# A change to a kernel

A Trainium2 kernel in raw Bass. Each change is traced through the code before it is run; then its result is given, and at the end why.

## The inputs

The reference program's inputs, by name, type and shape:

~~~text
x: float32 [4, 96, 32, 32]
L0_conv_weight: float32 [96, 96, 96]
L0_conv_bias: float32 [96]
L0_conv_mask: float32 [96, 96, 96]
L1_conv_in_proj_w: float32 [384, 96]
L1_conv_conv_w: float32 [192, 1, 3, 3]
L1_conv_conv_b: float32 [192]
L1_conv_x_proj_w: float32 [4, 38, 192]
L1_conv_dt_proj_w: float32 [4, 192, 6]
L1_conv_dt_proj_b: float32 [4, 192]
L1_conv_A_log: float32 [4, 192, 16]
L1_conv_Ds: float32 [4, 192]
L1_conv_ln_g: float32 [192]
L1_conv_ln_b: float32 [192]
L1_conv_c1_w: float32 [384, 192, 1, 1]
L1_conv_c1_b: float32 [384]
L1_conv_bn1_g: float32 [384]
L1_conv_bn1_b: float32 [384]
L1_conv_bn1_m: float32 [384]
L1_conv_bn1_v: float32 [384]
L1_conv_c2_w: float32 [384, 1, 3, 3]
L1_conv_c2_b: float32 [384]
L1_conv_bn2_g: float32 [384]
L1_conv_bn2_b: float32 [384]
L1_conv_bn2_m: float32 [384]
L1_conv_bn2_v: float32 [384]
L1_conv_c3_w: float32 [96, 384, 1, 1]
L1_conv_c3_b: float32 [96]
L1_conv_se1_w: float32 [48, 96]
L1_conv_se1_b: float32 [48]
L1_conv_se2_w: float32 [96, 48]
L1_conv_se2_b: float32 [96]
L2_attn_Wqkv: float32 [96, 288]
L2_attn_bqkv: float32 [288]
L2_attn_Wff: float32 [96, 96]
L2_attn_bff: float32 [96]
L2_ffn_W1: float32 [384, 96]
L2_ffn_b1: float32 [384]
L2_ffn_W2: float32 [96, 384]
L2_ffn_b2: float32 [96]
L3_attn_Wqkv: float32 [96, 288]
L3_attn_bqkv: float32 [288]
L3_attn_Wff: float32 [96, 96]
L3_attn_bff: float32 [96]
L3_ffn_W1: float32 [384, 96]
L3_ffn_b1: float32 [384]
L3_ffn_W2: float32 [96, 384]
L3_ffn_b2: float32 [96]
~~~

## The kernel

This version passes the check below. Parts that the changes do not touch are left out, as marked.

~~~python
from contextlib import ExitStack
import numpy as np
import concourse.bass as bass
from concourse import mybir
ALU = mybir.AluOpType
ACT = mybir.ActivationFunctionType
F32 = mybir.dt.float32
I32 = mybir.dt.int32
BF16 = mybir.dt.bfloat16
F16 = mybir.dt.float16
F8 = mybir.dt.float8e5
AX = mybir.AxisListType.X
NB, C, HW = 4, 96, 32
L = HW * HW
HL = L // 2
PW = HW + 2
E, R, N, K = 192, 6, 16, 4
EB = E - 128
Q = 32
HID = 4 * C
NH, D = 6, C // 6
CH = 128
NCH = L // CH
NT = 6
GN_EPS, LN_EPS, BN_EPS, PHI_EPS = 1e-5, 1e-5, 1e-5, 1e-12
FLAT = 2.0 ** -26
OFF01 = [[(0, [Q + 4 * t + q] * Q) for q in range(4)] for t in range(8)]
OFF2 = [[(q % 2, [2 * Q + 2 * t + q // 2] * Q) for q in range(4)] for t in range(16)]
DIAG = [[[(j, [Q * j + (r + 4 * t + q) % Q for r in range(Q)]) for q in range(4)] for t in range(5)] for j in range(3)]
PAIRS = [(OFF01[t], 0, 1, t) for t in range(8)] + [(OFF2[t], 3, 2, 8 + t) for t in range(16)] \
    + [(DIAG[j][t], j, j, 24 + t) for j in range(3) for t in range(5)]
NPAIR = len(PAIRS)
NSEL = 29
REPLICA = [[0, 0, 0, 0], [1, 1, 1, 1], [2, 2, 2, 2], [0, 1, 0, 1]]
def pair_index():
    c = np.zeros((128, NPAIR), np.int64)
    d = np.zeros((128, NPAIR), np.int64)
    seen = set()
# ... lines 39 to 50 left out
COLS = {}
NCOL = 0
# ... lines 53 to 59 left out
WEIGHTS = [
# ... lines 61 to 69 left out
CONSTS = [
    ("k_sel", (C, NSEL * 128), F32), ("k_rep", (C, 4 * 128), F32), ("k_grp", (C, C), F32), ("k_one", (128, 128), F32),
    ("k_id", (128, 128), F32), ("k_tri", (128, 128), F32), ("k_fold", (128, 64), F32), ("k_head", (C, C), F32),
    ("k_use", (128, 2 * NPAIR), F32),
]
EVENTS = """setup_w setup_dma pair_dma x_in out_dma setup pair_sym pad_zero
 g0_sum g0_mean g0_nm g0_sq g0_var g0_ve g0_rs g0_xn g1_sum g1_mean g1_nm g1_sq g1_var g1_ve g1_rs g1_xn
 pooled rep_mm rep_hi rep_sb rep_split pair_bc pair_pp pair_mm l0_out
 inproj xi_pad z_sb conv xi_sig xi_done xs_pool xs_act proj proj_act proj_dve
 dt_mm dt_x dt_nabs dt_u dt_w dt_t dt_t2 dt_pool dt_v dt_sum dec_max dec_tr flag
 f_tr f_vt f_g f_gm f_h f_hs f_y f_yo path_dve
 s_sel s_bc s_act s_step s_pre s_out setup_act c_rows xb_free
 comb fold ys lm_mean lm_xc lm_sq lm_var lm_rs lm_u c1_mm c1_act c2_dve c2_act c3_mm t3 se1 se1_r se2 se2_e l1_out
 a2_mean a2_xc a2_sq a2_var a2_rs a2_xn kv2 q2 kvs2 vk2 vkm2 m12 m1s2 att2 ao2
 b2_mean b2_xc b2_sq b2_var b2_rs b2_xn up2 up16_2 up8_2 dn2 dn16_2 fo2
 a3_mean a3_xc a3_sq a3_var a3_rs a3_xn kv3 q3 kvs3 vk3 vkm3 m13 m1s3 att3 ao3
 b3_mean b3_xc b3_sq b3_var b3_rs b3_xn up3 up16_3 up8_3 dn3 dn16_3 fo3
 dve_own act_own pool_own""".split()
ACT_OWN, DVE_OWN = 20, 108
SETUP = 16 * (len([n for n, _, _ in WEIGHTS if not n.startswith("pair")]) + len(CONSTS))
def hybrid_kernel(nc, x_dram, out_dram, w, k):
    with ExitStack() as ctx:
        def sb(name, shape, dt=F32):
            return ctx.enter_context(nc.sbuf_tensor(name, shape, dt))
        ev = {n: ctx.enter_context(nc.semaphore(n)) for n in EVENTS}
        pa = ctx.enter_context(nc.psum_tensor("pa", [128, L], F32))
        pb = ctx.enter_context(nc.psum_tensor("pb", [128, L], F32))
        pc = ctx.enter_context(nc.psum_tensor("pc", [128, L], F32))
        px = ctx.enter_context(nc.psum_tensor("px", [128, L], F32))
        ps3 = [pa, pb, pc]
        W = {n: sb(n, [shape[0], shape[1]]) for n, shape, _ in WEIGHTS
             if not n.startswith("pair") and not n.startswith("w_1_") and not n.startswith("w_2_")
             and not n.startswith("b_kv")}
        KC = {n: sb(n, [shape[0], shape[1]], BF16 if n == "k_sel" else dt) for n, shape, dt in CONSTS}
        bkv = {2: sb("bkv2", [128, 4 * C]), 3: sb("bkv3", [128, 4 * C])}
        w1q = {2: sb("w1q2", [C, HID], F8), 3: sb("w1q3", [C, HID], F8)}
        w2q = {2: sb("w2q2", [128, 3 * C], F8), 3: sb("w2q3", [128, 3 * C], F8)}
        wsym = sb("wsym", [128, NPAIR * C])
        cols = W["cols"]
        derived = sb("derived", [128, 64])
        tiny = sb("tiny", [128, 64])
        b8 = sb("b8", [128, 8], F8)
        ssum = sb("ssum", [128, 8])
        flag_f = sb("flag_f", [1, 8])
        flag_i = sb("flag_i", [1, 8], I32)
        x0 = sb("x0", [C, L])
        pad0 = sb("pad0", [C, PW * PW])
        rep = sb("rep", [128, 4 * L])
        pooled = sb("pooled", [C, L])
        split = sb("split", [C, 3 * L], BF16)
        pp = sb("pp", [128, 2 * HL])
        xa = sb("xa", [C, L])
        xb = sb("xb", [C, L])
        z = sb("z", [128, 2 * L])
        V = sb("V", [128, NT * L])
        Y = sb("Y", [128, NT * L])
        T = sb("T", [128, 2 * L])
        TMP = sb("TMP", [128, 9 * L])
        def wait_alone(engine, sem, value):
            with engine.register() as reg:
                engine.reg_mov(reg, value)
                engine.wait_ge(ev["setup"], 1)
                engine.wait_ge(sem, reg)
        def row(buf, i, rows=128):
            return buf[0:rows, i * L:(i + 1) * L]
        def col(name, i=0, rows=128, base=0):
            o = COLS[name] + i
            return cols[base:base + rows, o:o + 1]
        def img(ap):
            return ap.rearrange("p (h w) -> p h w", w=HW)
        def c_dir(d, c):
            return TMP[:, (5 + d) * L + c * CH:(5 + d) * L + (c + 1) * CH]
        def flip_img(ap):
            return ap.rearrange("p (w h) -> p h w", h=HW)
        D_S1, D_B1, D_S2, D_B2, D_DSA, D_DSB, D_NSE2, D_B1Q, D_B2Q, D_EPS, D_SIG, D_AMAX = 0, 3, 6, 9, 12, 13, 14, 15, 21, 23, 24, 25
        D_ONE = 31
        D_TMP = 32
        def dcol(i, rows=128):
            return derived[0:rows, i:i + 1]
        pads1 = TMP[:, 0:2 * PW * PW].rearrange("p (t h w) -> p t h w", t=2, w=PW)
        pads2 = TMP[:, 0:3 * PW * PW].rearrange("p (t h w) -> p t h w", t=3, w=PW)
        PAD3 = 3 * PW * PW
        small = sb("small", [C, 2 * C])
        vk_sb, m1_sb = small[:, 0:C], small[:, C:2 * C]
        x8 = row(V, 2, C).bitcast(F8)[:, 0:L]
        h16 = [row(Y, m).bitcast(F16)[:, 0:L] for m in range(3)]
        hb = [row(V, 3 + m).bitcast(F16)[:, 0:L] for m in range(3)]
# ... lines 157 to 160 left out
        def _(sp):
            for n in W:
                sp.dma_start(W[n][:, :], w[n][:, :]).then_inc(ev["setup_w"], 16)
            for n, _, _ in CONSTS:
                dst = rep[0:C, 0:NSEL * 128] if n == "k_sel" else KC[n][:, :]
                sp.dma_start(dst, k[n][:, :]).then_inc(ev["setup_w"], 16)
            for i in (2, 3):
                sp.dma_start(bkv[i][:, :], w[f"b_kv{i}"].broadcast_to([128, 4 * C])).then_inc(ev["setup_w"], 16)
# ... lines 169 to 171 left out
            for dst, name in ((wsym[:, :], "pair_w"), (V[:, 0:n], "pair_m"), (Y[:, 0:n], "pair_wt"), (TMP[:, 0:n], "pair_mt")):
                sp.dma_start(dst, w[name][:, :]).then_inc(ev["pair_dma"], 16)
            sp.sem_inc(ev["xb_free"], 1)
            with sp.Fori(0, NB) as s:
                sp.dma_start(x0[:, :], x_dram[bass.ds(s, 1), :, :].rearrange("a c l -> (a c) l")).then_inc(ev["x_in"], 16)
                sp.wait_ge(ev["fo3"], s + 1)
                sp.dma_start(out_dram[bass.ds(s, 1), :, :].rearrange("a c l -> (a c) l"), xb[:, :]).then_inc(ev["out_dma"], 16)
                wait_alone(sp, ev["out_dma"], s * 16 + 16)
                sp.sem_inc(ev["xb_free"], 1)
        @block.tensor
        def _(pe):
            mm = nc.tensor.matmul
            def group_norm(g, s):
                pe.wait_ge(ev[g + "_sum"], s + 1)
                mm(px[0:C, 0:1], KC["k_grp"][:, :], tiny[0:C, 0:1], start=True, stop=True).then_inc(ev[g + "_mean"], 1)
                pe.wait_ge(ev[g + "_sq"], s + 1)
                mm(px[0:C, 1:2], KC["k_grp"][:, :], tiny[0:C, 2:3], start=True, stop=True).then_inc(ev[g + "_var"], 1)
            def layer_norm(g, s, x, sq, ready):
                pe.wait_ge(ev[ready], s + 1)
                for h in range(2):
                    last = mm(pa[0:C, h * HL:(h + 1) * HL], KC["k_one"][0:C, 0:C], x[:, h * HL:(h + 1) * HL], start=True, stop=True)
                last.then_inc(ev[g + "_mean"], 1)
                pe.wait_ge(ev[g + "_sq"], s + 1)
                for h in range(2):
                    last = mm(pb[0:C, h * HL:(h + 1) * HL], KC["k_one"][0:C, 0:C], sq[:, h * HL:(h + 1) * HL], start=True, stop=True)
                last.then_inc(ev[g + "_var"], 1)
# ... lines 198 to 224 left out
            def layer1_in(s):
# ... lines 226 to 228 left out
                for i, (dst, m) in enumerate(((pa, 128), (pb, 128), (pc, 128), (px, 64))):
                    for h in range(2):
                        last = mm(dst[0:m, h * HL:(h + 1) * HL], W["w_in"][:, i * 128:i * 128 + m], xn[:, h * HL:(h + 1) * HL],
                                  start=True, stop=True)
                    last.then_inc(ev["inproj"], 1)
                pe.wait_ge(ev["xi_done"], s * 2 + 2)
                xiA, xiB = row(V, 0), row(TMP, 4, EB)
                for t in range(2):
                    for h in range(2):
                        cs = slice(h * HL, (h + 1) * HL)
                        mm(ps3[t][:, cs], W["w_xp"][:, t * 128:(t + 1) * 128], xiA[:, cs], start=True, stop=False)
                        last = mm(ps3[t][:, cs], W["w_xp"][0:EB, 256 + t * 128:256 + (t + 1) * 128], xiB[:, cs],
                                  start=False, stop=True)
                    last.then_inc(ev["proj"], 1)
                pe.wait_ge(ev["proj_act"], s * 4 + 4)
                pe.wait_ge(ev["proj_dve"], s * 4 + 4)
                for j in range(NT):
                    if j >= 3:
                        pe.wait_ge(ev["dt_x"], s * NT + j - 2)
                    p = ps3[j % 3]
                    for h in range(2):
# ... lines 250 to 252 left out
                        else:
                            for b in range(2):
                                d = 2 * (j - K) + b
                                last = mm(p[64 * b:64 * b + 64, cs], W["w_dt"][Q * d:Q * d + Q, 128:E],
                                          T[Q * d:Q * d + Q, cs], start=True, stop=True)
                    last.then_inc(ev["dt_mm"], 1)
                pe.wait_ge(ev["dec_max"], s + 1)
                pe.transpose(pa[0:1, 0:128], tiny[:, 8:9], KC["k_id"][:, :]).then_inc(ev["dec_tr"], 1)
            def flat_scan(s):
                vt = [TMP[:, i * 896:(i + 1) * 896] for i in range(2)]
                gt = [TMP[:, 1792 + i * 512:1792 + (i + 1) * 512] for i in range(2)]
                hs = [TMP[:, 2816 + i * E:2816 + (i + 1) * E] for i in range(2)]
                def turn(c):
                    cs = slice(c * CH, (c + 1) * CH)
                    if c:
                        pe.wait_ge(ev["f_vt"], s * NCH + c)
                    for j in range(NT):
                        pe.transpose(pa[:, j * 128:(j + 1) * 128], V[:, j * L + c * CH:j * L + (c + 1) * CH], KC["k_id"][:, :])
                    pe.transpose(pa[:, 768:896], T[:, cs], KC["k_id"][:, :]).then_inc(ev["f_tr"], 1)
                    if c:
                        pe.wait_ge(ev["f_gm"], s * NCH + c)
                    for d in range(K):
                        last = mm(pb[:, d * 128:(d + 1) * 128], T[:, cs], c_dir(d, c), start=True, stop=True)
                    last.then_inc(ev["f_g"], 1)
                pe.wait_ge(ev["c_rows"], s * 5 + 5)
                turn(0)
                for c in range(NCH):
                    v, g, hb = vt[c % 2], gt[c % 2], hs[(c + 1) % 2]
                    if c + 1 < NCH:
                        turn(c + 1)
                    pe.wait_ge(ev["f_vt"], s * NCH + c + 1)
                    if c:
                        pe.wait_ge(ev["f_hs"], s * NCH + c)
                    for d in range(K):
                        o = HL + 0
                        mm(pb[Q * d:Q * d + Q, o:o + 128], v[:, 768 + Q * d:768 + Q * d + Q], v[:, d * 128:(d + 1) * 128],
                           start=True, stop=True)
                        b0 = (K + d // 2) * 128 + 64 * (d % 2)
                        last = mm(pb[Q * d:Q * d + Q, o + 128:o + E], v[:, 768 + Q * d:768 + Q * d + Q], v[:, b0:b0 + 64],
                                  start=True, stop=True)
                    last.then_inc(ev["f_h"], 1)
                    pe.wait_ge(ev["f_gm"], s * NCH + c + 1)
                    if c:
                        pe.wait_ge(ev["f_yo"], s * NCH + c)
                    for d in range(K):
                        gd = g[:, d * 128:(d + 1) * 128]
                        mm(pc[:, d * 128:(d + 1) * 128], v[:, d * 128:(d + 1) * 128], gd, start=True, stop=(c == 0))
                        if c:
                            mm(pc[:, d * 128:(d + 1) * 128], hb[:, 0:128], c_dir(d, c), start=False, stop=True)
                        j, b = K + d // 2, d % 2
                        dst = pc[64 * b:64 * b + 64, j * 128:(j + 1) * 128]
                        last = mm(dst, v[:, j * 128 + 64 * b:j * 128 + 64 * b + 64], gd, start=True, stop=(c == 0))
                        if c:
                            last = mm(dst, hb[:, 128:E], c_dir(d, c), start=False, stop=True)
                    last.then_inc(ev["f_y"], 1)
            def full_scan(s):
                for j in range(NT):
                    with pe.Fori(0, N) as n:
                        at = s * NT * N + j * N + n
                        pe.wait_ge(ev["s_sel"], at + 1)
                        for i, p in enumerate((pa, pb)):
                            for h in range(2):
                                last = mm(p[:, h * HL:(h + 1) * HL], TMP[:, 7 * L:7 * L + 128],
                                          T[:, i * L + h * HL:i * L + (h + 1) * HL], start=True, stop=True)
                        last.then_inc(ev["s_bc"], 1)
            def layer1_out(s):
                pe.wait_ge(ev["comb"], s + 1)
                for h in range(2):
                    last = mm(pa[0:64, h * HL:(h + 1) * HL], KC["k_fold"][:, :], row(V, 3)[:, h * HL:(h + 1) * HL], start=True, stop=True)
                last.then_inc(ev["fold"], 1)
                pe.wait_ge(ev["ys"], s + 1)
                ones = KC["k_one"]
                for h in range(2):
                    cs = slice(h * HL, (h + 1) * HL)
                    mm(pb[:, cs], ones[:, :], row(V, 2)[:, cs], start=True, stop=False)
                    last = mm(pb[:, cs], ones[0:EB, :], row(V, 4, EB)[:, cs], start=False, stop=True)
                last.then_inc(ev["lm_mean"], 1)
                pe.wait_ge(ev["lm_sq"], s + 1)
                for h in range(2):
                    cs = slice(h * HL, (h + 1) * HL)
                    mm(pc[:, cs], ones[:, :], row(Y, 2)[:, cs], start=True, stop=False)
                    last = mm(pc[:, cs], ones[0:EB, :], row(Y, 3, EB)[:, cs], start=False, stop=True)
                last.then_inc(ev["lm_var"], 1)
                pe.wait_ge(ev["lm_u"], s + 1)
                for m in range(3):
                    for h in range(2):
                        cs = slice(h * HL, (h + 1) * HL)
                        mm(ps3[m][:, cs], W["w_c1"][:, m * 128:(m + 1) * 128], row(V, 0)[:, cs], start=True, stop=False)
                        last = mm(ps3[m][:, cs], W["w_c1"][0:EB, 384 + m * 128:384 + (m + 1) * 128], row(V, 1, EB)[:, cs],
                                  start=False, stop=True)
                    last.then_inc(ev["c1_mm"], 1)
                for m in range(3):
                    pe.wait_ge(ev["c2_act"], s * 3 + m + 1)
                    for h in range(2):
                        last = mm(pa[0:C, h * HL:(h + 1) * HL], W["w_c3"][:, m * C:(m + 1) * C],
                                  row(Y, m)[:, h * HL:(h + 1) * HL], start=(m == 0), stop=(m == 2), skip_group_check=True)
                last.then_inc(ev["c3_mm"], 1)
                pe.wait_ge(ev["t3"], s + 1)
                mm(pb[0:48, 0:1], W["w_se1"][:, :], tiny[0:C, 9:10], start=True, stop=True).then_inc(ev["se1"], 1)
                pe.wait_ge(ev["se1_r"], s + 1)
                mm(pb[0:C, HL:HL + 1], W["w_se2"][:, :], tiny[0:48, 10:11], start=True, stop=True).then_inc(ev["se2"], 1)
            def attention(i, s, x, ready):
                g = f"a{i}"
# ... lines 356 to 369 left out
                pe.wait_ge(ev[f"vkm{i}"], s + 1)
                mm(pb[0:C, 0:C], vk_sb, W[f"w_ff{i}"][:, :], start=True, stop=True).then_inc(ev[f"m1{i}"], 1)
                pe.wait_ge(ev[f"m1s{i}"], s + 1)
                for h in range(2):
# ... lines 374 to 392 left out
            with pe.Fori(0, NB) as s:
                layer0(s)
                layer1_in(s)
                wait_alone(pe, ev["flag"], s + 1)
                flat = pe.value_load(flag_i[0:1, 0:1], min_val=0, max_val=1)
                with pe.If(flat):
# ... lines 399 to 410 left out
        def _(act):
            fn = nc.scalar.activation
            own = Chain(act, ev["act_own"], ACT_OWN, wait_alone)
            def group_norm(g, s, x, junk):
                act.wait_ge(ev[g + "_nm"], s + 1)
                fn(junk, x, ACT.Square, bias=tiny[0:C, 1:2], accum_out=tiny[0:C, 2:3]).then_inc(ev[g + "_sq"], 1)
                act.wait_ge(ev[g + "_ve"], s + 1)
                own(fn(tiny[0:C, 4:5], tiny[0:C, 3:4], ACT.Ln), s)
                fn(tiny[0:C, 4:5], tiny[0:C, 4:5], ACT.Exp, scale=-0.5).then_inc(ev[g + "_rs"], 1)
            def inverse_root(g, s, rows, var, scale):
                act.wait_ge(ev[g + "_var"], s + 1)
                own(fn(row(Y, 4, rows), var, ACT.Ln, scale=scale, bias=dcol(D_EPS, rows)), s)
                own(fn(row(Y, 4, rows), row(Y, 4, rows), ACT.Exp, scale=-0.5), s)
                fn(row(Y, 5, rows), row(Y, 4, rows), ACT.Square).then_inc(ev[g + "_rs"], 1)
            def layer_norm(g, s):
                act.wait_ge(ev[g + "_xc"], s + 1)
                fn(row(V, 1, C), row(V, 0, C), ACT.Square).then_inc(ev[g + "_sq"], 1)
                inverse_root(g, s, C, pb[0:C, :], -1.0)
            def layer0(s):
                act.wait_ge(ev["x_in"], s * 16 + 16)
                group_norm("g0", s, x0[:, :], pooled[:, :])
                for j in range(4):
                    act.wait_ge(ev["rep_mm"], s * 4 + j + 1)
                    fn(row(rep, j), px[:, :], ACT.Copy).then_inc(ev["rep_sb"], 1)
                    if j < 3:
                        act.wait_ge(ev["rep_sb"], s * 4 + j + 1)
                        fn(split[:, j * L:(j + 1) * L], rep[0:C, j * L:(j + 1) * L], ACT.Copy).then_inc(ev["rep_hi"], 1)
            def layer1_in(s):
                group_norm("g1", s, xa[:, :], row(TMP, 7, C))
                act.wait_ge(ev["pad_zero"], s * 2 + 1)
                for i, p in enumerate((pa, pb)):
                    act.wait_ge(ev["inproj"], s * 4 + i + 1)
                    fn(pads1[:, i, 1:1 + HW, 1:1 + HW], img(p[:, :]), ACT.Copy).then_inc(ev["xi_pad"], 1)
                act.wait_ge(ev["inproj"], s * 4 + 4)
                fn(row(z, 0), pc[:, :], ACT.Copy).then_inc(ev["z_sb"], 1)
                fn(row(z, 1, EB), px[0:EB, :], ACT.Copy).then_inc(ev["z_sb"], 1)
                for i in range(2):
                    act.wait_ge(ev["conv"], s * 2 + i + 1)
                    fn(row(TMP, 6 + i), row(TMP, 3 + 2 * i), ACT.Sigmoid, bias=col("conv_b", i)).then_inc(ev["xi_sig"], 1)
                act.wait_ge(ev["xi_done"], s * 2 + 2)
                lo, hi = TMP[0:64, 4 * L:5 * L], TMP[64:128, 4 * L:5 * L]
                fn(V[0:64, 4 * L:5 * L], lo, ACT.Copy).then_inc(ev["xs_act"], 1)
                fn(V[64:128, 4 * L:5 * L], hi[:, ::-1], ACT.Copy).then_inc(ev["xs_act"], 1)
                fn(flip_img(V[0:64, 5 * L:6 * L]), img(lo), ACT.Copy).then_inc(ev["xs_act"], 1)
                fn(flip_img(V[64:128, 5 * L:6 * L])[:, ::-1, ::-1], img(hi), ACT.Copy).then_inc(ev["xs_act"], 1)
                for d in range(K):
                    act.wait_ge(ev["proj"], s * 2 + 1)
                    to_order(fn_copy, T[Q * d:Q * d + Q, 0:L], pa[Q * d:Q * d + Q, :], d).then_inc(ev["proj_act"], 1)
                for j in range(NT):
                    act.wait_ge(ev["dt_mm"], s * NT + j + 1)
                    if j >= 2:
                        act.wait_ge(ev["dt_t2"], s * NT + j - 1)
                    fn(row(TMP, j % 2), ps3[j % 3][:, :], ACT.Identity, bias=col("dt_b", j)).then_inc(ev["dt_x"], 1)
                    act.wait_ge(ev["dt_nabs"], s * NT + j + 1)
                    own(fn(row(TMP, 2 + j % 2), row(TMP, 2 + j % 2), ACT.Exp), s)
                    fn(row(Y, j), row(TMP, 2 + j % 2), ACT.Ln, bias=one_col).then_inc(ev["dt_u"], 1)
                    if j:
                        sum_dt(j - 1, s)
                sum_dt(NT - 1, s)
            def sum_dt(j, s):
                act.wait_ge(ev["dt_pool"], s * NT + j + 1)
                if j:
                    act.wait_ge(ev["dt_sum"], s * NT + j)
                fn(row(TMP, 7), row(Y, j), ACT.Copy, accum_out=ssum[:, j:j + 1]).then_inc(ev["dt_sum"], 1)
            def fn_copy(out, in_):
                return fn(out, in_, ACT.Copy)
            def flat_scan(s):
                def out(c):
                    act.wait_ge(ev["f_y"], s * NCH + c + 1)
                    fn(Y[:, :].rearrange("p (j l) -> p j l", j=NT)[:, :, c * CH:(c + 1) * CH],
                       pc[:, 0:NT * CH].rearrange("p (j l) -> p j l", j=NT), ACT.Copy).then_inc(ev["f_yo"], 1)
                for c in range(NCH):
                    act.wait_ge(ev["f_tr"], s * NCH + c + 1)
                    if c >= 2:
                        act.wait_ge(ev["f_y"], s * NCH + c - 1)
                    fn(TMP[:, (c % 2) * 896:(c % 2 + 1) * 896], pa[:, 0:896], ACT.Copy).then_inc(ev["f_vt"], 1)
                    if c:
                        out(c - 1)
                out(NCH - 1)
            def full_scan(s):
                for j in range(NT):
                    with act.Fori(0, N) as n:
                        at = s * NT * N + j * N + n
                        act.wait_ge(ev["s_sel"], at + 1)
                        fn(row(TMP, 1), row(Y, j), ACT.Exp, scale=tiny[:, 12:13])
                        fn(row(TMP, 2), row(TMP, 0), ACT.Sigmoid, scale=tiny[:, 12:13], bias=dcol(D_SIG)).then_inc(ev["s_act"], 1)
            def layer1_out(s):
                act.wait_ge(ev["lm_xc"], s + 1)
                fn(row(Y, 2), row(Y, 0), ACT.Square)
                fn(row(Y, 3, EB), row(Y, 1, EB), ACT.Square).then_inc(ev["lm_sq"], 1)
                inverse_root("lm", s, 128, pc[:, :], -C / E)
                act.wait_ge(ev["pad_zero"], s * 2 + 2)
                for m in range(3):
                    act.wait_ge(ev["c1_mm"], s * 3 + m + 1)
                    fn(pads2[:, m, 1:1 + HW, 1:1 + HW], img(ps3[m][:, :]), ACT.Relu, scale=dcol(D_S1 + m), bias=dcol(D_B1 + m)) \
                        .then_inc(ev["c1_act"], 1)
                for m in range(3):
                    act.wait_ge(ev["c2_dve"], s * 3 + m + 1)
                    fn(row(Y, m), row(TMP, 4 + m), ACT.Relu, scale=dcol(D_S2 + m), bias=dcol(D_B2 + m)).then_inc(ev["c2_act"], 1)
                act.wait_ge(ev["c3_mm"], s + 1)
                fn(row(V, 2, C), pa[0:C, :], ACT.Identity, bias=col("c3_b", 0, C), accum_out=tiny[0:C, 9:10]).then_inc(ev["t3"], 1)
                act.wait_ge(ev["se1"], s + 1)
                fn(tiny[0:48, 10:11], pb[0:48, 0:1], ACT.Relu, scale=1.0 / L, bias=col("se1_b", 0, 48)).then_inc(ev["se1_r"], 1)
                act.wait_ge(ev["se2"], s + 1)
                fn(tiny[0:C, 11:12], pb[0:C, HL:HL + 1], ACT.Exp, scale=-1.0, bias=dcol(D_NSE2, C)).then_inc(ev["se2_e"], 1)
            def attention(i, s):
                layer_norm(f"a{i}", s)
                act.wait_ge(ev[f"q{i}"], s + 1)
                own(fn(row(V, 3, C), pc[0:C, :], ACT.Identity, bias=col(f"bq{i}", 0, C)), s)
                act.wait_ge(ev[f"m1{i}"], s + 1)
                fn(m1_sb, pb[0:C, 0:C], ACT.Copy).then_inc(ev[f"m1s{i}"], 1)
            def feed_forward(i, s):
                layer_norm(f"b{i}", s)
                for m in range(3):
                    act.wait_ge(ev[f"up{i}"], s * 3 + m + 1)
                    fn(h16[m], ps3[m][:, :], ACT.Copy).then_inc(ev[f"up16_{i}"], 1)
                act.wait_ge(ev[f"dn{i}"], s + 1)
                fn(y16, pa[0:C, :], ACT.Copy).then_inc(ev[f"dn16_{i}"], 1)
            one_col = dcol(D_ONE)
            act.wait_ge(ev["setup_dma"], 1)
            own.k0(fn(derived[:, D_TMP + 6:D_TMP + 12], derived[:, D_TMP:D_TMP + 6], ACT.Ln))
            fn(derived[:, D_TMP + 6:D_TMP + 12], derived[:, D_TMP + 6:D_TMP + 12], ACT.Exp, scale=-0.5).then_inc(ev["setup_act"], 1)
            act.wait_ge(ev["setup"], 1)
            with act.Fori(0, NB) as s:
                own.start()
                layer0(s)
                layer1_in(s)
                wait_alone(act, ev["flag"], s + 1)
                flat = act.value_load(flag_i[0:1, 0:1], min_val=0, max_val=1)
                with act.If(flat):
# ... lines 541 to 552 left out
        def _(dve):
            v = nc.vector
            own = Chain(dve, ev["dve_own"], DVE_OWN, wait_alone)
            mul, add, sub = ALU.mult, ALU.add, ALU.subtract
            def newton(g, s, out, first, square, value):
                own(v.tensor_tensor(square, square, value, mul), s)
                own(v.tensor_scalar(square, square, -0.5, 1.5, mul, add), s)
                own(v.tensor_tensor(out, first, square, mul), s)
# ... lines 561 to 573 left out
            def layer_norm(g, s, x, out):
# ... lines 575 to 581 left out
                if out.dtype == F8:
                    v.tensor_tensor(out, row(V, 0, C), sq, mul, saturate=False).then_inc(ev[g + "_xn"], 1)
                else:
                    v.tensor_tensor(out, row(V, 0, C), sq, mul).then_inc(ev[g + "_xn"], 1)
# ... lines 586 to 619 left out
            def depthwise(s, acc, pad, w, done):
                for t in range(9):
                    src = pad[:, t // 3:t // 3 + HW, t % 3:t % 3 + HW]
                    if t == 0:
                        ins = v.tensor_scalar(img(acc), src, col(*w(t)), None, mul)
                    else:
                        ins = v.scalar_tensor_tensor(img(acc), src, col(*w(t)), img(acc), mul, add)
                    if t < 8:
                        own(ins, s)
                ins.then_inc(ev[done], 1)
            def layer1_in(s):
# ... lines 631 to 634 left out
                for i in range(2):
                    dve.wait_ge(ev["xi_sig"], s * 2 + i + 1)
                    v.scalar_tensor_tensor(row(V, 0) if i == 0 else row(TMP, 4), row(TMP, 3 + 2 * i), col("conv_b", i),
                                           row(TMP, 6 + i), add, mul).then_inc(ev["xi_done"], 1)
                dve.wait_ge(ev["proj"], s * 2 + 2)
                for d in range(K):
                    to_order(v.tensor_copy, T[Q * d:Q * d + Q, L:2 * L], pb[Q * d:Q * d + Q, :], d).then_inc(ev["proj_dve"], 1)
                for j in range(NT + 1):
                    if j < NT:
                        x, u, t = row(TMP, j % 2), row(TMP, 2 + j % 2), row(TMP, 5 + j % 2)
                        dve.wait_ge(ev["dt_x"], s * NT + j + 1)
                        v.scalar_tensor_tensor(u, x, -1.0, x, mul, ALU.min).then_inc(ev["dt_nabs"], 1)
                        dve.wait_ge(ev["dt_u"], s * NT + j + 1)
                        if j >= 2:
                            dve.wait_ge(ev["dt_pool"], s * NT + j - 1)
                        own(v.tensor_scalar(t, u, 1.0, -1.0, add, add), s)
                        own(v.tensor_tensor(t, u, t, sub), s)
                        v.scalar_tensor_tensor(t, x, 0.0, t, ALU.max, add).then_inc(ev["dt_t2"], 1)
                    if j:
                        dve.wait_ge(ev["dt_pool"], s * NT + j)
                        if j == 1:
                            dve.wait_ge(ev["xs_pool"], s * 3 + 3)
                            dve.wait_ge(ev["proj"], s * 2 + 2)
                            dve.wait_ge(ev["xs_act"], s * 4 + 4)
                        v.tensor_tensor(row(V, j - 1), row(V, j - 1), row(Y, j - 1), mul).then_inc(ev["dt_v"], 1)
                dve.wait_ge(ev["dt_sum"], s * NT + NT)
                own(v.tensor_tensor(ssum[:, 0:NT], ssum[:, 0:NT], derived[:, D_AMAX:D_AMAX + NT], mul), s)
                v.reduce_max(tiny[:, 8:9], ssum[:, 0:NT], AX).then_inc(ev["dec_max"], 1)
                dve.wait_ge(ev["dec_tr"], s + 1)
                own(v.reduce_max(flag_f[0:1, 0:1], pa[0:1, 0:128], AX), s)
                own(v.tensor_scalar(flag_f[0:1, 1:2], flag_f[0:1, 0:1], FLAT, None, ALU.is_lt), s)
                v.tensor_copy(flag_i[0:1, 0:1], flag_f[0:1, 1:2]).then_inc(ev["flag"], 1)
            def flat_scan(s):
                tri = KC["k_tri"]
                mask = tri[:, :].rearrange("p (a l) -> p a l", a=1).broadcast_to([128, K, 128])
                hs = [TMP[:, 2816 + i * E:2816 + (i + 1) * E] for i in range(2)]
                for c in range(NCH):
                    g = TMP[:, 1792 + (c % 2) * 512:1792 + (c % 2 + 1) * 512]
                    dve.wait_ge(ev["f_g"], s * NCH + c + 1)
                    if c >= 2:
                        dve.wait_ge(ev["f_y"], s * NCH + c - 1)
                    v.tensor_tensor(g.rearrange("p (a l) -> p a l", a=K), pb[:, 0:HL].rearrange("p (a l) -> p a l", a=K), mask, mul) \
                        .then_inc(ev["f_gm"], 1)
                    dve.wait_ge(ev["f_h"], s * NCH + c + 1)
                    if c:
                        dve.wait_ge(ev["f_hs"], s * NCH + c)
                        if c >= 2:
                            dve.wait_ge(ev["f_y"], s * NCH + c)
                        v.tensor_tensor(hs[c % 2], hs[(c + 1) % 2], pb[:, HL:HL + E], add).then_inc(ev["f_hs"], 1)
                    else:
                        v.tensor_copy(hs[0], pb[:, HL:HL + E]).then_inc(ev["f_hs"], 1)
            def full_scan(s):
                S, a, q, g, h, acc = (row(TMP, i) for i in range(6))
                ident = KC["k_id"]
                dve.wait_ge(ev["c_rows"], s * 5 + 5)
                for j in range(NT):
                    pre = (s * NT + j) * 3
                    v.memset(row(TMP, 6), 0.0).then_inc(ev["s_pre"], 1)
                    v.memset(acc, 0.0).then_inc(ev["s_pre"], 1)
                    dve.wait_ge(ev["s_pre"], pre + 2)
                    v.tensor_tensor_scan(S, row(Y, j), row(TMP, 6), 0.0, add, add).then_inc(ev["s_pre"], 1)
                    wait_alone(dve, ev["s_pre"], pre + 3)
                    with dve.Fori(0, N) as n:
                        at = s * NT * N + j * N + n
                        for b in range(2):
                            d = j if j < K else 2 * (j - K) + b
                            v.tensor_copy(TMP[:, 7 * L + 64 * b:7 * L + 64 * b + 64],
                                          ident[:, bass.ds(n + Q * d, 1)].broadcast_to([128, 64]))
                        v.tensor_scalar(tiny[:, 12:13], cols[:, bass.ds(n + (COLS["A_log"] + j * N), 1)], -1.0, None, mul) \
                            .then_inc(ev["s_sel"], 1)
                        dve.wait_ge(ev["s_act"], at + 1)
                        v.tensor_tensor(g, row(V, j), q, mul).then_inc(ev["s_step"], 1)
                        dve.wait_ge(ev["s_step"], at * 5 + 1)
                        dve.wait_ge(ev["s_bc"], at + 1)
                        v.tensor_tensor(g, g, pa[:, :], mul).then_inc(ev["s_step"], 1)
                        dve.wait_ge(ev["s_step"], at * 5 + 2)
                        v.tensor_tensor_scan(h, a, g, 0.0, mul, add).then_inc(ev["s_step"], 1)
                        dve.wait_ge(ev["s_step"], at * 5 + 3)
                        v.tensor_tensor(h, h, pb[:, :], mul).then_inc(ev["s_step"], 1)
                        dve.wait_ge(ev["s_step"], at * 5 + 4)
                        v.tensor_tensor(acc, acc, h, add).then_inc(ev["s_step"], 1)
                        dve.wait_ge(ev["s_step"], at * 5 + 5)
                    v.tensor_copy(row(Y, j), acc).then_inc(ev["s_out"], 1)
                    dve.wait_ge(ev["s_out"], s * NT + j + 1)
            def layer1_out(s):
                dve.wait_ge(ev["f_yo"], s * NCH + NCH)
                dve.wait_ge(ev["s_out"], s * NT + NT)
                y = [row(Y, j) for j in range(NT)]
                t1, t2, ysA, tB, ysB = (row(V, i) for i in range(5))
                own(v.tensor_tensor(t1, y[0], y[1][:, ::-1], add), s)
                own(v.tensor_tensor(img(t2), flip_img(y[2]), flip_img(y[3])[:, ::-1, ::-1], add), s)
                v.tensor_tensor(img(tB[0:64, :]), img(y[4][0:64, :]), flip_img(y[5][0:64, :]), add)
                v.tensor_tensor(img(tB[64:128, :]), img(y[4][64:128, :])[:, ::-1, ::-1], flip_img(y[5][64:128, :])[:, ::-1, ::-1], add) \
                    .then_inc(ev["comb"], 1)
                v.scalar_tensor_tensor(ysA, t1, dcol(D_DSA), t2, add, add)
                dve.wait_ge(ev["fold"], s + 1)
                v.tensor_scalar(ysB[0:EB, :], pa[0:EB, :], dcol(D_DSB, EB), None, add).then_inc(ev["ys"], 1)
                dve.wait_ge(ev["ys"], s + 1)
                xcA, xcB = row(Y, 0), row(Y, 1, EB)
                dve.wait_ge(ev["lm_mean"], s + 1)
                own(v.scalar_tensor_tensor(xcA, pb[:, :], C / E, ysA, mul, add), s)
                v.scalar_tensor_tensor(xcB, pb[0:EB, :], C / E, ysB[0:EB, :], mul, add).then_inc(ev["lm_xc"], 1)
                dve.wait_ge(ev["lm_rs"], s + 1)
                rs, sq = row(Y, 4), row(Y, 5)
                own(v.tensor_scalar(t1, pc[:, :], -C / E, LN_EPS, mul, add), s)
                newton("lm", s, sq, rs, sq, t1)
                own(v.scalar_tensor_tensor(xcA, xcA, col("ln_g", 0), sq, mul, mul), s)
                own(v.scalar_tensor_tensor(xcB, xcB, col("ln_g", 1, EB), sq[0:EB, :], mul, mul), s)
                dve.wait_ge(ev["z_sb"], s * 2 + 2)
                v.scalar_tensor_tensor(row(V, 0), xcA, col("ln_b", 0), row(z, 0), add, mul)
                v.scalar_tensor_tensor(row(V, 1, EB), xcB, col("ln_b", 1, EB), row(z, 1, EB), add, mul).then_inc(ev["lm_u"], 1)
                for m in range(3):
                    dve.wait_ge(ev["c1_act"], s * 3 + m + 1)
                    depthwise(s, row(TMP, 4 + m), pads2[:, m], lambda t, m=m: ("c2_w", 9 * m + t), "c2_dve")
                dve.wait_ge(ev["se2_e"], s + 1)
                own(v.tensor_scalar(tiny[0:C, 11:12], tiny[0:C, 11:12], 1.0, None, add), s)
                own(v.reciprocal(tiny[0:C, 11:12], tiny[0:C, 11:12]), s)
                own(v.tensor_scalar(tiny[0:C, 11:12], tiny[0:C, 11:12], 1.0, None, add), s)
                dve.wait_ge(ev["xb_free"], s + 1)
                v.scalar_tensor_tensor(xb[:, :], row(V, 2, C), tiny[0:C, 11:12], xa[:, :], mul, add).then_inc(ev["l1_out"], 1)
                dve.wait_ge(ev["l1_out"], s + 1)
            def attention(i, s):
# ... lines 757 to 765 left out
                dve.wait_ge(ev[f"att{i}"], s + 1)
                v.scalar_tensor_tensor(xa[:, :], pc[0:C, :], col(f"bff{i}", 0, C), xb[:, :], add, add).then_inc(ev[f"ao{i}"], 1)
                dve.wait_ge(ev[f"ao{i}"], s + 1)
            def feed_forward(i, s):
                layer_norm(f"b{i}", s, xa[:, :], x8)
                for m in range(3):
                    dve.wait_ge(ev[f"up16_{i}"], s * 3 + m + 1)
                    own(v.tensor_scalar(hb[m], h16[m], dcol(D_B1Q + 3 * (i - 2) + m), 0.0, add, ALU.max), s, True)
                    v.tensor_copy(h8[m], hb[m], saturate=False).then_inc(ev[f"up8_{i}"], 1)
                dve.wait_ge(ev[f"dn16_{i}"], s + 1)
                own(v.tensor_scalar(yb16, y16, dcol(D_B2Q + i - 2, C), None, add), s)
                v.tensor_tensor(xb[:, :], xa[:, :], yb16, add).then_inc(ev[f"fo{i}"], 1)
                dve.wait_ge(ev[f"fo{i}"], s + 1)
            dve.wait_ge(ev["setup_w"], SETUP)
# ... lines 780 to 793 left out
                def three(n):
                    return cols[:, COLS[n]:COLS[n] + 3]
# ... lines 796 to 825 left out
            with dve.Fori(0, NB) as s:
                own.start()
                layer0(s)
                layer1_in(s)
                wait_alone(dve, ev["flag"], s + 1)
                flat = dve.value_load(flag_i[0:1, 0:1], min_val=0, max_val=1)
                with dve.If(flat):
# ... lines 833 to 843 left out
                    attention(i, s)
                    feed_forward(i, s)
                own.end()
        @block.gpsimd
        def _(pool):
            g = nc.gpsimd
            pool.wait_ge(ev["setup"], 1)
            with pool.Fori(0, NB) as s:
                g.memset(TMP[:, 0:2 * PW * PW], 0.0).then_inc(ev["pad_zero"], 1)
                wait_alone(pool, ev["xi_done"], s * 2 + 1)
                src = row(V, 0)
                g.tensor_copy(row(V, 1), src[:, ::-1]).then_inc(ev["xs_pool"], 1)
                g.tensor_copy(flip_img(row(V, 2)), img(src)).then_inc(ev["xs_pool"], 1)
                g.tensor_copy(flip_img(row(V, 3))[:, ::-1, ::-1], img(src)).then_inc(ev["xs_pool"], 1)
                for j in range(NT):
                    pool.wait_ge(ev["dt_t2"], s * NT + j + 1)
                    g.tensor_tensor(row(Y, j), row(Y, j), row(TMP, 5 + j % 2), ALU.add).then_inc(ev["dt_pool"], 1)
                wait_alone(pool, ev["dt_sum"], s * NT + NT)
                g.memset(TMP[:, 5 * L:9 * L], 0.0).then_inc(ev["c_rows"], 1)
                wait_alone(pool, ev["c_rows"], s * 5 + 1)
                for d in range(K):
                    r = slice(Q * d, Q * d + Q)
                    g.tensor_copy(TMP[r, (5 + d) * L:(6 + d) * L], T[r, L:2 * L]).then_inc(ev["c_rows"], 1)
                wait_alone(pool, ev["comb"], s + 1)
                g.memset(TMP[:, 0:PAD3], 0.0).then_inc(ev["pad_zero"], 1)
                wait_alone(pool, ev["c2_act"], s * 3 + 3)
class Chain:
    def __init__(self, engine, sem, per, wait_alone):
        self.engine, self.sem, self.per, self.wait_alone, self.k, self.base = engine, sem, per, wait_alone, 0, 0
    def k0(self, ins):
        ins.then_inc(self.sem, 1)
        self.base += 1
        self.engine.wait_ge(self.sem, self.base)
    def start(self):
        self.k = 0
    def __call__(self, ins, s, alone=False):
        ins.then_inc(self.sem, 1)
        self.k += 1
        wait = self.wait_alone if alone else type(self.engine).wait_ge
        wait(self.engine, self.sem, s * self.per + (self.base + self.k))
    def end(self):
        assert self.k == self.per, (self.k, self.per)
def to_order(copy, out, src, d):
    if d == 0:
        return copy(out, src)
    if d == 1:
        return copy(out, src[:, ::-1])
    dst = out.rearrange("p (w h) -> p h w", h=HW)
    return copy(dst if d == 2 else dst[:, ::-1, ::-1], src.rearrange("p (h w) -> p h w", w=HW))
def build(nc):
    x = nc.dram_tensor("x_dram", (NB, C, L), F32, kind="ExternalInput").ap()
    w = {n: nc.dram_tensor(n + "_dram", shape, dt, kind="ExternalInput").ap() for n, shape, dt in WEIGHTS}
    k = {n: nc.dram_tensor(n + "_dram", shape, dt, kind="ExternalInput").ap() for n, shape, dt in CONSTS}
    out = nc.dram_tensor("out_dram", (NB, C, L), F32, kind="ExternalOutput").ap()
    hybrid_kernel(nc, x, out, w, k)
def constants():
# ... lines 900 to 911 left out
    return {
# ... lines 913 to 918 left out
        "k_fold": np.tile(np.eye(64, dtype=f), (2, 1)),
# ... lines 920 to 922 left out
def layout(i):
# ... lines 924 to 926 left out
    def put(name, a, at=0, base=0):
        a = np.asarray(a, f).reshape(a.shape[0], -1)
        o = COLS[name] + at
        cols[base:base + a.shape[0], o:o + a.shape[1]] = a
    def put_ab(name, a, n=1):
        put(name, a[:128])
        for b in (0, 64):
            put(name, a[128:], n, b)
    def put_m(name, a, n=1):
        for m in range(3):
            put(name, a[128 * m:128 * (m + 1)], n * m)
# ... lines 938 to 960 left out
    for l in (2, 3):
# ... lines 962 to 967 left out
        out[f"b_kv{l}"] = np.tile(i[f"L{l}_attn_bqkv"][C:], 2)[None]
# ... lines 969 to 994 left out
def kernel(**inputs):
    import concourse.bacc as bacc
    from concourse.bass_utils import run_bass_kernel_spmd
    inputs = {n: np.asarray(a) for n, a in inputs.items()}
    nc = bacc.Bacc("TRN2", target_bir_lowering=False, num_devices=1)
    build(nc)
    arrays = {"x": inputs["x"].reshape(NB, C, L), **layout(inputs), **constants()}
    arrays = {n + "_dram": np.ascontiguousarray(a) for n, a in arrays.items()}
    r = run_bass_kernel_spmd(nc, [arrays], core_ids=[0])
    return r.results[0]["out_dram"].reshape(NB, C, HW, HW)
~~~

## The check

Each version is built for the chip and then run in the instruction-level simulator with its race detector on. The run must end, and the outputs must be finite and agree with the reference within bounds. A version can fail by a data race, a semaphore race, a deadlock, NaN or inf, wrong values, a read of memory that it has not written, or a refusal by the build. The simulator fills memory that was never written with NaN and refuses most reads of bytes that still belong to an earlier tile. The race detector takes semaphore waits and drains, with what follows from them, as order. Queue order serves between TensorE's matmuls and transposes, except in the row-tile case below; on another engine it does not order a compute instruction's write after an earlier compute instruction's read, whatever the distance. It also counts as data races, when nothing orders them, two engines on one PSUM bank and 32-partition quadrant, reads included; two matmuls from different row tiles of one tiling mode into one bank and quadrant; and two Pool instructions in which different Q7 cores both read or both write the same 16 partitions, the cores being counted from each operand's start partition. A wait on an engine's compute instruction covers its earlier compute instructions. Most reads of SBUF or PSUM bytes last written under another tensor's name are refused, padding included.

## Change 1, to the kernel above

~~~diff
--- before.py
+++ after.py
@@ -23,6 +23,7 @@
 NCH = L // CH
 NT = 6
 GN_EPS, LN_EPS, BN_EPS, PHI_EPS = 1e-5, 1e-5, 1e-5, 1e-12
+LOG_EXP = "natural_log_exp_and_others"
 FLAT = 2.0 ** -26
 OFF01 = [[(0, [Q + 4 * t + q] * Q) for q in range(4)] for t in range(8)]
 OFF2 = [[(q % 2, [2 * Q + 2 * t + q // 2] * Q) for q in range(4)] for t in range(16)]
@@ -76,7 +77,7 @@
  g0_sum g0_mean g0_nm g0_sq g0_var g0_ve g0_rs g0_xn g1_sum g1_mean g1_nm g1_sq g1_var g1_ve g1_rs g1_xn
  pooled rep_mm rep_hi rep_sb rep_split pair_bc pair_pp pair_mm l0_out
  inproj xi_pad z_sb conv xi_sig xi_done xs_pool xs_act proj proj_act proj_dve
- dt_mm dt_x dt_nabs dt_u dt_w dt_t dt_t2 dt_pool dt_v dt_sum dec_max dec_tr flag
+ dt_mm dt_x dt_nabs dt_u dt_w dt_t dt_t2 dt_pool dt_v dec_max dec_tr flag
  f_tr f_vt f_g f_gm f_h f_hs f_y f_yo path_dve
  s_sel s_bc s_act s_step s_pre s_out setup_act c_rows xb_free
  comb fold ys lm_mean lm_xc lm_sq lm_var lm_rs lm_u c1_mm c1_act c2_dve c2_act c3_mm t3 se1 se1_r se2 se2_e l1_out
@@ -85,7 +86,7 @@
  a3_mean a3_xc a3_sq a3_var a3_rs a3_xn kv3 q3 kvs3 vk3 vkm3 m13 m1s3 att3 ao3
  b3_mean b3_xc b3_sq b3_var b3_rs b3_xn up3 up16_3 up8_3 dn3 dn16_3 fo3
  dve_own act_own pool_own""".split()
-ACT_OWN, DVE_OWN = 20, 108
+ACT_OWN, DVE_OWN = 20, 109
 SETUP = 16 * (len([n for n, _, _ in WEIGHTS if not n.startswith("pair")]) + len(CONSTS))
 def hybrid_kernel(nc, x_dram, out_dram, w, k):
     with ExitStack() as ctx:
@@ -109,7 +110,7 @@
         derived = sb("derived", [128, 64])
         tiny = sb("tiny", [128, 64])
         b8 = sb("b8", [128, 8], F8)
-        ssum = sb("ssum", [128, 8])
+        ssum = sb("ssum", [128, 16])
         flag_f = sb("flag_f", [1, 8])
         flag_i = sb("flag_i", [1, 8], I32)
         x0 = sb("x0", [C, L])
@@ -138,7 +139,8 @@
         def img(ap):
             return ap.rearrange("p (h w) -> p h w", w=HW)
         def c_dir(d, c):
-            return TMP[:, (5 + d) * L + c * CH:(5 + d) * L + (c + 1) * CH]
+            return c_rows[d][:, c * CH:(c + 1) * CH]
+        c_rows = [xb, row(TMP, 4), row(TMP, 7), row(TMP, 8)]
         def flip_img(ap):
             return ap.rearrange("p (w h) -> p h w", h=HW)
         D_S1, D_B1, D_S2, D_B2, D_DSA, D_DSB, D_NSE2, D_B1Q, D_B2Q, D_EPS, D_SIG, D_AMAX = 0, 3, 6, 9, 12, 13, 14, 15, 21, 23, 24, 25
@@ -272,9 +274,9 @@
                     if c:
                         pe.wait_ge(ev["f_gm"], s * NCH + c)
                     for d in range(K):
-                        last = mm(pb[:, d * 128:(d + 1) * 128], T[:, cs], c_dir(d, c), start=True, stop=True)
+                        last = mm(pb[:, d * 128:(d + 1) * 128], T[0:(128 if d else C), cs], c_dir(d, c), start=True, stop=True)
                     last.then_inc(ev["f_g"], 1)
-                pe.wait_ge(ev["c_rows"], s * 5 + 5)
+                pe.wait_ge(ev["c_rows"], s * 8 + 8)
                 turn(0)
                 for c in range(NCH):
                     v, g, hb = vt[c % 2], gt[c % 2], hs[(c + 1) % 2]
@@ -298,12 +300,12 @@
                         gd = g[:, d * 128:(d + 1) * 128]
                         mm(pc[:, d * 128:(d + 1) * 128], v[:, d * 128:(d + 1) * 128], gd, start=True, stop=(c == 0))
                         if c:
-                            mm(pc[:, d * 128:(d + 1) * 128], hb[:, 0:128], c_dir(d, c), start=False, stop=True)
+                            mm(pc[:, d * 128:(d + 1) * 128], hb[0:(128 if d else C), 0:128], c_dir(d, c), start=False, stop=True)
                         j, b = K + d // 2, d % 2
                         dst = pc[64 * b:64 * b + 64, j * 128:(j + 1) * 128]
                         last = mm(dst, v[:, j * 128 + 64 * b:j * 128 + 64 * b + 64], gd, start=True, stop=(c == 0))
                         if c:
-                            last = mm(dst, hb[:, 128:E], c_dir(d, c), start=False, stop=True)
+                            last = mm(dst, hb[0:(128 if d else C), 128:E], c_dir(d, c), start=False, stop=True)
                     last.then_inc(ev["f_y"], 1)
             def full_scan(s):
                 for j in range(NT):
@@ -447,6 +449,7 @@
                 for i in range(2):
                     act.wait_ge(ev["conv"], s * 2 + i + 1)
                     fn(row(TMP, 6 + i), row(TMP, 3 + 2 * i), ACT.Sigmoid, bias=col("conv_b", i)).then_inc(ev["xi_sig"], 1)
+                nc.scalar.preload_act_table_set(LOG_EXP)
                 act.wait_ge(ev["xi_done"], s * 2 + 2)
                 lo, hi = TMP[0:64, 4 * L:5 * L], TMP[64:128, 4 * L:5 * L]
                 fn(V[0:64, 4 * L:5 * L], lo, ACT.Copy).then_inc(ev["xs_act"], 1)
@@ -456,22 +459,18 @@
                 for d in range(K):
                     act.wait_ge(ev["proj"], s * 2 + 1)
                     to_order(fn_copy, T[Q * d:Q * d + Q, 0:L], pa[Q * d:Q * d + Q, :], d).then_inc(ev["proj_act"], 1)
+                dt_in(0, s)
                 for j in range(NT):
-                    act.wait_ge(ev["dt_mm"], s * NT + j + 1)
-                    if j >= 2:
-                        act.wait_ge(ev["dt_t2"], s * NT + j - 1)
-                    fn(row(TMP, j % 2), ps3[j % 3][:, :], ACT.Identity, bias=col("dt_b", j)).then_inc(ev["dt_x"], 1)
+                    if j + 1 < NT:
+                        dt_in(j + 1, s)
                     act.wait_ge(ev["dt_nabs"], s * NT + j + 1)
                     own(fn(row(TMP, 2 + j % 2), row(TMP, 2 + j % 2), ACT.Exp), s)
-                    fn(row(Y, j), row(TMP, 2 + j % 2), ACT.Ln, bias=one_col).then_inc(ev["dt_u"], 1)
-                    if j:
-                        sum_dt(j - 1, s)
-                sum_dt(NT - 1, s)
-            def sum_dt(j, s):
-                act.wait_ge(ev["dt_pool"], s * NT + j + 1)
-                if j:
-                    act.wait_ge(ev["dt_sum"], s * NT + j)
-                fn(row(TMP, 7), row(Y, j), ACT.Copy, accum_out=ssum[:, j:j + 1]).then_inc(ev["dt_sum"], 1)
+                    fn(row(Y, j), row(TMP, 2 + j % 2), ACT.Ln, bias=one_col, accum_out=ssum[:, j:j + 1]).then_inc(ev["dt_u"], 1)
+            def dt_in(j, s):
+                act.wait_ge(ev["dt_mm"], s * NT + j + 1)
+                if j >= 2:
+                    act.wait_ge(ev["dt_t2"], s * NT + j - 1)
+                fn(row(TMP, j % 2), ps3[j % 3][:, :], ACT.Identity, bias=col("dt_b", j)).then_inc(ev["dt_x"], 1)
             def fn_copy(out, in_):
                 return fn(out, in_, ACT.Copy)
             def flat_scan(s):
@@ -494,6 +493,7 @@
                         act.wait_ge(ev["s_sel"], at + 1)
                         fn(row(TMP, 1), row(Y, j), ACT.Exp, scale=tiny[:, 12:13])
                         fn(row(TMP, 2), row(TMP, 0), ACT.Sigmoid, scale=tiny[:, 12:13], bias=dcol(D_SIG)).then_inc(ev["s_act"], 1)
+                nc.scalar.preload_act_table_set(LOG_EXP)
             def layer1_out(s):
                 act.wait_ge(ev["lm_xc"], s + 1)
                 fn(row(Y, 2), row(Y, 0), ACT.Square)
@@ -528,6 +528,7 @@
                 fn(y16, pa[0:C, :], ACT.Copy).then_inc(ev[f"dn16_{i}"], 1)
             one_col = dcol(D_ONE)
             act.wait_ge(ev["setup_dma"], 1)
+            nc.scalar.preload_act_table_set(LOG_EXP)
             own.k0(fn(derived[:, D_TMP + 6:D_TMP + 12], derived[:, D_TMP:D_TMP + 6], ACT.Ln))
             fn(derived[:, D_TMP + 6:D_TMP + 12], derived[:, D_TMP + 6:D_TMP + 12], ACT.Exp, scale=-0.5).then_inc(ev["setup_act"], 1)
             act.wait_ge(ev["setup"], 1)
@@ -649,7 +650,7 @@
                             dve.wait_ge(ev["dt_pool"], s * NT + j - 1)
                         own(v.tensor_scalar(t, u, 1.0, -1.0, add, add), s)
                         own(v.tensor_tensor(t, u, t, sub), s)
-                        v.scalar_tensor_tensor(t, x, 0.0, t, ALU.max, add).then_inc(ev["dt_t2"], 1)
+                        v.scalar_tensor_tensor(t, x, 0.0, t, ALU.max, add, accum_out=ssum[:, 6 + j:7 + j]).then_inc(ev["dt_t2"], 1)
                     if j:
                         dve.wait_ge(ev["dt_pool"], s * NT + j)
                         if j == 1:
@@ -657,7 +658,8 @@
                             dve.wait_ge(ev["proj"], s * 2 + 2)
                             dve.wait_ge(ev["xs_act"], s * 4 + 4)
                         v.tensor_tensor(row(V, j - 1), row(V, j - 1), row(Y, j - 1), mul).then_inc(ev["dt_v"], 1)
-                dve.wait_ge(ev["dt_sum"], s * NT + NT)
+                dve.wait_ge(ev["dt_t2"], s * NT + NT)
+                own(v.tensor_tensor(ssum[:, 0:NT], ssum[:, 0:NT], ssum[:, NT:2 * NT], add), s)
                 own(v.tensor_tensor(ssum[:, 0:NT], ssum[:, 0:NT], derived[:, D_AMAX:D_AMAX + NT], mul), s)
                 v.reduce_max(tiny[:, 8:9], ssum[:, 0:NT], AX).then_inc(ev["dec_max"], 1)
                 dve.wait_ge(ev["dec_tr"], s + 1)
@@ -686,7 +688,7 @@
             def full_scan(s):
                 S, a, q, g, h, acc = (row(TMP, i) for i in range(6))
                 ident = KC["k_id"]
-                dve.wait_ge(ev["c_rows"], s * 5 + 5)
+                dve.wait_ge(ev["c_rows"], s * 8 + 8)
                 for j in range(NT):
                     pre = (s * NT + j) * 3
                     v.memset(row(TMP, 6), 0.0).then_inc(ev["s_pre"], 1)
@@ -850,20 +852,29 @@
             pool.wait_ge(ev["setup"], 1)
             with pool.Fori(0, NB) as s:
                 g.memset(TMP[:, 0:2 * PW * PW], 0.0).then_inc(ev["pad_zero"], 1)
+                wait_alone(pool, ev["inproj"], s * 4 + 4)
+                g.memset(c_rows[3], 0.0).then_inc(ev["c_rows"], 1)
+                wait_alone(pool, ev["xb_free"], s + 1)
+                g.memset(c_rows[0][:, :], 0.0).then_inc(ev["c_rows"], 1)
                 wait_alone(pool, ev["xi_done"], s * 2 + 1)
                 src = row(V, 0)
                 g.tensor_copy(row(V, 1), src[:, ::-1]).then_inc(ev["xs_pool"], 1)
                 g.tensor_copy(flip_img(row(V, 2)), img(src)).then_inc(ev["xs_pool"], 1)
                 g.tensor_copy(flip_img(row(V, 3))[:, ::-1, ::-1], img(src)).then_inc(ev["xs_pool"], 1)
+                wait_alone(pool, ev["xi_done"], s * 2 + 2)
+                g.memset(c_rows[2], 0.0).then_inc(ev["c_rows"], 1)
+                wait_alone(pool, ev["xs_act"], s * 4 + 4)
+                wait_alone(pool, ev["proj"], s * 2 + 2)
+                g.memset(c_rows[1], 0.0).then_inc(ev["c_rows"], 1)
+                wait_alone(pool, ev["proj_dve"], s * 4 + 4)
+                wait_alone(pool, ev["c_rows"], s * 8 + 4)
+                for d in range(K):
+                    r = slice(Q * d, Q * d + Q)
+                    g.tensor_copy(c_rows[d][r, :], T[r, L:2 * L]).then_inc(ev["c_rows"], 1)
+                wait_alone(pool, ev["c_rows"], s * 8 + 8)
                 for j in range(NT):
                     pool.wait_ge(ev["dt_t2"], s * NT + j + 1)
                     g.tensor_tensor(row(Y, j), row(Y, j), row(TMP, 5 + j % 2), ALU.add).then_inc(ev["dt_pool"], 1)
-                wait_alone(pool, ev["dt_sum"], s * NT + NT)
-                g.memset(TMP[:, 5 * L:9 * L], 0.0).then_inc(ev["c_rows"], 1)
-                wait_alone(pool, ev["c_rows"], s * 5 + 1)
-                for d in range(K):
-                    r = slice(Q * d, Q * d + Q)
-                    g.tensor_copy(TMP[r, (5 + d) * L:(6 + d) * L], T[r, L:2 * L]).then_inc(ev["c_rows"], 1)
                 wait_alone(pool, ev["comb"], s + 1)
                 g.memset(TMP[:, 0:PAD3], 0.0).then_inc(ev["pad_zero"], 1)
                 wait_alone(pool, ev["c2_act"], s * 3 + 3)
~~~

### Trace

1. The diff in order.
- New `LOG_EXP` name; event `dt_sum` removed; `DVE_OWN` 108 to 109; `ssum` 8 to 16 columns.
- `c_dir` now reads `c_rows = [xb, row(TMP, 4), row(TMP, 7), row(TMP, 8)]` instead of TMP rows 5 to 8.
- PE: direction 0 contracts over C = 96 partitions of T, hs and xb; `c_rows` waits become `s * 8 + 8`.
- ACT: three `preload_act_table_set`; `dt_in(j + 1)` is issued ahead of Exp/Ln of j; Ln gains `accum_out=ssum[:, j:j + 1]`; `sum_dt` is gone.
- DVE: `dt_t2` instruction gains `accum_out=ssum[:, 6 + j:7 + j]`; one added `own` add; `full_scan` waits 8.
- Pool: four separate memsets and four copies move ahead of the dt loop.

2. Counts. Per sample Pool posts `c_rows` four times for memsets and four for copies. For s=0 the internal wait is 4 and the final 8; for s=1, 12 and 16; for s=3, 28 and 32. Only Pool increments it, and both consumers use `s * 8 + 8`. DVE gains one `own`, matching 109. ACT keeps its one `own` per j, the removed `sum_dt` held none, so 20 stands. No printed line still waits on `dt_sum`.

3. Can the look-ahead on ACT deadlock? `dt_in(0)` needs `dt_mm` 1. At j=0, `dt_in(1)` needs `dt_mm` 2 and no `dt_t2`. At j=1, `dt_in(2)` waits `dt_t2` >= 1, which DVE posts after `dt_u` 1, issued by ACT in trip 0. At j=4, `dt_in(5)` waits `dt_t2` >= 4, needing `dt_u` 4 from trip 3. PE's j=5 waits `dt_x` >= 3. DVE reaches its t2 of index 3 after `dt_pool` 2 and, from the multiply of trip 3, `dt_pool` 3; Pool posts those from `dt_t2` 1 to 3. Every `dt_t2` wait of ACT's look-ahead points to an earlier trip.

4. Does the look-ahead overwrite something live? `dt_in(j + 1)` writes TMP row (j+1)%2, last read by DVE for index j-1; `dt_t2` >= j says that index has finished. Rows 0 and 1 held `pads1`; both convs ended before `xi_sig`, and this lies after `xi_done`. In PSUM, PE refills `ps3[j % 3]` after `dt_x` j-2, the evacuation of index j-3. The u rows 2 and 3 are rewritten by DVE only after its own `dt_u` wait for index j-2 and an `own` wait covering its reading of u.

5. Pool's moved waits. It first posts `pad_zero`, so ACT is released. `inproj` 4 comes from PE without Pool. `xb_free` for s=0 is met by `sp.sem_inc(ev["xb_free"], 1)`; for s=1 SP posts 2 after the store of sample 0, which needs only `fo3` of sample 0. `xi_done`, `xs_act`, `proj` and `proj_dve` all come from engines that have not yet needed `xs_pool` or `dt_pool`: DVE issues the four `proj_dve` copies before its dt loop, and its `xs_pool` wait is later, at j=1. No cycle forms.

6. Is xb free when Pool clears it? Earlier readers are attention, DVE and the store. `fo3` precedes the store and `wait_alone(sp, ev["out_dma"], s * 16 + 16)` precedes the increment. Pool waits `s + 1`. Afterwards PE reads xb in `c_dir(0, c)`; DVE next writes it after `f_yo` at NCH, which follows `f_y`, hence those reads. On the full branch DVE has passed `c_rows` 8. The left-out layer0 lines cannot be checked for use of xb; none printed touches it there.

7. TMP row 4. It holds xiB until ACT's four copies and PE's projections have read it; the memset follows `xs_act` 4 and `proj` 2, the second `proj` covering both t. Flat scan's scratch ends at 2816 + 2*192 = 3200, under 4096, so row 4 survives. Full scan's h is row 4, but that branch waits for 8 and does not read `c_rows`. `pads2` ends at 3468, also below; `row(TMP, 4 + m)` is written after the scan.

8. Rows 7 and 8. Row 7 carries the sigmoid output for i=1, read by DVE before `xi_done` 2; Pool waits for exactly that. The g1 Square junk precedes it through the norm chain. Row 8 has no printed user before the scan. Rows 5 and 6, now the t rows only, collide with neither.

9. Pool neighbours. A copy at `r = 32d..32d+31` counts its cores from partition 32d, so its core 0 writes 32 to 47 for d=1, where the memset used core 2. `wait_alone(pool, ev["c_rows"], s * 8 + 4)` stands between them. The four copies use disjoint partitions, in T too, and the wait at 8 precedes the adds. T rows are complete by `proj_dve` 4.

10. Contraction over 96. `xb[:, cs]` has 96 partitions, and `T[0:C]`, `hb[0:C]` match. Only rows 0 to 31 of xb are nonzero, so dropping rows 96 to 127 loses only zero products. Every read row was written by memset or copy. The start=False matmul follows a start=True one over the same output columns and partitions, and both operands start at partition 0. `layer_norm` already contracts fp32 over `[0:C]`.

11. The sum. Previously ACT summed Y after Pool's `u + t`. Now ssum[j] sums Ln, ssum[6+j] sums t, and the new add joins them: equal up to rounding, feeding only the FLAT comparison. Columns reach 11 of 16. ACT's accumulations are covered by DVE's `dt_u` waits, DVE's by `dt_t2` at 6. The op feeding the second accumulator is `add`. The Trainium skill does not say whether `scalar_tensor_tensor` offers `accum_out`, so this is a small build risk.

12. Removed ACT wait on `dt_pool`: ACT later rewrites Y in flat scan, but `flag` follows DVE's `dt_pool` wait at NT. That closes it.

13. Table preload. The Trainium skill's activation page lists `natural_log_exp_and_others` with both exp and ln, and says cheap filler functions sit in every set and the compiler loads a set where needed. A preload touches no tensor. The builder's method itself is unseen.

14. Forecast: it should pass. The riskiest new access is Pool clearing and filling xb, closed by `wait_alone(pool, ev["xb_free"], s + 1)` before, and the `c_rows` 8 and `f_yo` waits after. What remains is the builder's acceptance of the preload and the DVE accumulator.

Verdict before the run: it passes the check (chance of passing: 83 in 100).

### Result

The version passed the check.

## Why change 1 passed

A near version failed with a data race:

~~~text
RaceCondition: Serialization hazard (Pool instruction with Q7 core 0 reading SBUF partitions 32-47 then Pool instruction with Q7 core 2 reading SBUF partitions 32-47): the earlier instruction is Pool instruction #14 and engine Pool is only synchronized with Pool instructions through #12 when the current instruction issues; two Q7 cores both reading, or both writing, the same 16 SBUF partitions at the same time can corrupt data and hang the Pool engine (seen on trn2 hardware). Make the Pool engine wait for the earlier instruction's completion before it issues the current one.
Earlier instruction:
[cut]
~~~

From that version to this one:

~~~diff
--- before.py
+++ after.py
@@ -872,4 +872,5 @@
                     r = slice(Q * d, Q * d + Q)
                     g.tensor_copy(c_rows[d][r, :], T[r, L:2 * L]).then_inc(ev["c_rows"], 1)
+                wait_alone(pool, ev["c_rows"], s * 8 + 8)
                 for j in range(NT):
                     pool.wait_ge(ev["dt_t2"], s * NT + j + 1)
~~~

The most breakable place is Pool's new sequence: four copies, then adds over all partitions. The copy for `d` = 1 reads `T[r, L:2 * L]` from partition 32, so its core 0 reads partitions 32-47. `g.tensor_tensor(row(Y, j), ...)` starts at partition 0, so core 2 reads 32-47.

The deciding rule comes from the message: two Q7 cores both reading, or both writing, the same 16 partitions must be separated by a wait for completion. The GPSIMD skill page adds that consecutive Pool instructions are no barrier between cores.

`wait_alone(pool, ev["c_rows"], s * 8 + 8)` is that wait. It needs all four memsets and all four copies. The near version differs only by lacking it. There the last `c_rows` wait, `s * 8 + 4`, covers the memsets but none of the copies, and the `dt_t2` 1 on which the first add waits comes from a DVE chain that has not waited for the copies. Its message, core 0 then core 2 on 32-47 with #14 not covered by the synchronization through #12, likely names the `d` = 1 copy and a following add; the pair itself is cut.

In the kernel before the change the adds preceded the copies, and the next full-width Pool memset stood behind `wait_alone(pool, ev["comb"], s + 1)`, reached through the `c_rows` consumers.

On a chip. No chip run of this version is shown, and a pass in the simulator leaves that open.

The trace in hindsight. The forecast was right. Step 9 decided it: it counted cores from each operand's start and placed the wait at 8 before the adds, though it used the copy against the memset as its example.

Step 3 is false in "from the multiply of trip 3, `dt_pool` 3": that multiply follows the t2 of index 3, which needs only `dt_pool` 2. Step 8 is false in "Rows 5 and 6, now the t rows only": row 5 is also a convolution accumulator, row 6 a sigmoid output, and both serve the full scan.

The pass settles step 11's doubt about `accum_out` and step 13's about the preload for this build. Step 6 left the unprinted layer0 lines open.

To carry over. When Pool copies that start at partition 32 or higher are moved in front of full-width Pool instructions, count the Q7 cores from each operand's start and look between them for a Pool wait from which the copies' completion follows, or a drain.
